# A change to a kernel

A Trainium2 kernel in raw Bass. Each change is traced through the code before it is run; then its result is given, and at the end why.

## The inputs

From the reference program:

~~~python
kernel_name = 'mk_seq_preln_d1_jaxref_r4_c3c013'
~~~

The reference program's inputs, by name, type and shape:

~~~text
L0_attn_x: float32 [4, 2048, 512]
L0_attn_time_maa_k: float32 [1, 1, 512]
L0_attn_time_maa_v: float32 [1, 1, 512]
L0_attn_time_maa_r: float32 [1, 1, 512]
L0_attn_time_maa_g: float32 [1, 1, 512]
L0_attn_time_decay: float32 [32, 1]
L0_attn_time_faaaa: float32 [32, 1]
L0_attn_Wr: float32 [512, 512]
L0_attn_Wk: float32 [512, 512]
L0_attn_Wv: float32 [512, 512]
L0_attn_Wg: float32 [512, 512]
L0_attn_Wo: float32 [512, 512]
L0_attn_gamma: float32 [512]
L0_attn_beta: float32 [512]
L0_ffn_W0: float32 [2048, 512]
L0_ffn_bias0: float32 [2048]
L0_ffn_W1: float32 [512, 2048]
L0_ffn_bias1: float32 [512]
~~~

## The kernel

This version passes the check below. Parts that the changes do not touch are left out, as marked.

~~~python
from contextlib import ExitStack
import numpy as np
import concourse.bass as bass
from concourse import mybir
F32, F16, I32, U16 = mybir.dt.float32, mybir.dt.float16, mybir.dt.int32, mybir.dt.uint16
ALU = mybir.AluOpType
ACT = mybir.ActivationFunctionType
AX = mybir.AxisListType
P = 128
C = 512
H, N = 32, 16
G = C // P
HID = 2048
Q = 64
BT, NT = 256, 2
# ... lines 16 to 31 left out
def rsqrt_step(eng, k, done, at, x, y, t):
# ... lines 33 to 36 left out
    elif k == 1:
        op = eng.tensor_scalar(y.bitcast(I32), t.bitcast(I32), -1.0, float(RSQRT_MAGIC), ALU.mult, ALU.add)
    elif k % 3 == 2:
        op = eng.tensor_tensor(t, y, y, ALU.mult)
    elif k % 3 == 0:
# ... lines 42 to 45 left out
PASSES = ((0, 0), (0, 1), (1, 0))
STACK_PER = 16 * 3
STEADY = 3
# ... lines 49 to 55 stand in the diff
SQRT_BIAS = 0x1FC00000
POW2_PER = 7
def piece(n, place):
    return PIECES * n + PREPARED_AT[n].index(place) if n < 2 and place in PREPARED_AT[n] else None
def rows(t):
    return slice(P * t, P * t + P)
def by_head(ap):
    return ap.rearrange("p (h d) -> p h d", h=H)
def program(nc, ctx, a, consts, x, out, wd, nb):
    def sb(name, shape, dt=F32, own=ctx):
        return own.enter_context(nc.sbuf_tensor(name, shape, dt))
    def ps(name, shape, dt=F32):
        return ctx.enter_context(nc.psum_tensor(name, shape, dt))
    def sem(name):
        return ctx.enter_context(nc.semaphore(name))
# ... lines 71 to 76 left out
    ident = sb("ident", [P, P])
    WT = sb("WT", [P, 5, 2, G, C], F16)
    rho = sb("rho", [P, 5])
# ... lines 80 to 109 left out
    mix = sb("mix", [P, 2, 2, G, BT], F16)
    B = ps("B", [P, C])
    YT = ps("YT", [P, 3, C])
    Y = YT[:, 0:2, :]
    T32 = YT[:, 2, :]
    s_ident, s_const, s_maa, s_tin, s_b = (sem(f"s_{v}") for v in ("ident", "const", "maa", "tin", "b"))
    s_xa, s_st, s_kx, s_rx = (sem(f"s_{v}") for v in ("xa", "st", "kx", "rx"))
    s_raw = [sem(f"s_raw{t}") for t in range(PIECES)]
    s_stash = [sem(f"s_stash{t}") for t in range(PIECES)]
    s_psq, s_pm, s_pall, s_pscl, s_ptr, s_phi, s_plo = (
        sem(f"s_{v}") for v in ("psq", "pm", "pall", "pscl", "ptr", "phi", "plo"))
    s_ones = sem("s_ones")
    s_xr = [sem(f"s_xr{t}") for t in range(2)]
    s_vbd = [sem(f"s_vbd{t}") for t in range(NT)]
    s_w = [sem(f"s_w{t}") for t in range(RING)]
    s_e0, s_n, s_x, s_t = (sem(f"s_{v}") for v in ("e0", "n", "x", "t"))
    s_bn, s_va, s_rs, s_mean, s_xn, s_X, s_xT, s_carry, s_dx, s_mix, s_mh, s_ml = (
        sem(f"s_{v}") for v in ("bn", "va", "rs", "mean", "xn", "X", "xT", "carry", "dx", "mix", "mh", "ml"))
    s_xw, s_xwT = sem("s_xw"), sem("s_xwT")
    s_yw, s_ywT = sem("s_yw"), sem("s_ywT")
    s_pK, s_pR, s_pG, s_pV, s_kh, s_kl, s_rh, s_rl = (
        sem(f"s_{v}") for v in ("pK", "pR", "pG", "pV", "kh", "kl", "rh", "rl"))
    s_vh, s_vl, s_vw, s_vwh, s_vwl, s_kN, s_tg, s_gT = (
        sem(f"s_{v}") for v in ("vh", "vl", "vw", "vwh", "vwl", "kN", "tg", "gT"))
    s_sc, s_am, s_ah, s_al, s_av, s_in, s_kv, s_km, s_S, s_wsf, s_Sh, s_Sl, s_yi, s_y = (
        sem(f"s_{v}") for v in ("sc", "am", "ah", "al", "av", "in", "kv", "km", "S", "wsf", "Sh", "Sl", "yi", "y"))
    s_ylo = sem("s_ylo")
    s_sq, s_gs, s_gn, s_yn, s_yT, s_af, s_yg, s_ygh, s_ygl, s_Wo, s_x1, s_zero = (
        sem(f"s_{v}") for v in ("sq", "gs", "gn", "yn", "yT", "af", "yg", "ygh", "ygl", "Wo", "x1", "zero"))
    s_fbn, s_xh, s_fx, s_up, s_h, s_dn, s_e, s_o = (
        sem(f"s_{v}") for v in ("fbn", "xh", "fx", "up", "h", "dn", "e", "o"))
# ... lines 141 to 153 left out
    def of_rows(first, last):
        return slice(int(first > ROWS), 1 + int(last == LATER))
# ... lines 156 to 161 left out
        at = of_rows(first, last)
# ... lines 163 to 166 left out
    def dve_power_half(eng, n, k):
# ... lines 168 to 172 left out
        at = slice(EDGES[first], EDGES[last + 1])
        rsqrt_step(eng, k, s_rs, powers(n), rs_a[:, at], rs_r[:, at], rs_t[:, at])
    def dve_last_powers(eng, kind):
# ... lines 176 to 179 left out
        at = slice(EDGES[kind], EDGES[kind + 1])
# ... lines 181 to 183 left out
        at = of_rows(*has(n))
        eng.wait_ge(s_rs, powers(n) + RSQRT_STEPS)
        eng.scalar_tensor_tensor(out=rs_n[:, at, :], in0=mv[:, at, :, 0], scalar=-1.0,
                                 in1=rs_r[:, :].rearrange("p (k c) -> p k c", k=2)[:, at, 0:NT],
                                 op0=ALU.mult, op1=ALU.mult).then_inc(s_mean, 1)
    def dve_dx(eng, n):
        eng.wait_ge(s_xT, NT * (n + 1))
        eng.wait_ge(s_carry, n + 1)
        eng.tensor_tensor(dx[:, :, :], xnT[:, :, 0:BT], xnT[:, :, 1:BT + 1], ALU.subtract).then_inc(s_dx, 1)
# ... lines 193 to 208 left out
    def act_xT(eng, n):
# ... lines 210 to 213 left out
        for t in range(NT):
            eng.wait_ge(s_X, NT * n + t + 1)
            src = T32 if t else B[:, :]
            eng.activation(xnT[:, :, 1 + P * t:1 + P * t + P], src.rearrange("p (g t) -> p g t", g=G),
                           ACT.Copy).then_inc(s_xT, 1)
# ... lines 219 to 230 left out
    def act_x_join(eng, n):
# ... lines 232 to 235 left out
        src = x_wordsT.rearrange("p (h t g k) -> p h g t k", h=2, t=NT, g=G)
        dst = halves(xnT[:, :, 1:BT + 1]).rearrange("p g (t k) h -> p h g t k", t=NT)
        for h in range(2):
            eng.activation(dst[:, h], src[:, h], ACT.Copy).then_inc(s_xT, 1)
    def act_mix_hi(eng, n, m):
# ... lines 241 to 243 left out
        elif due(2 * n):
            eng.wait_ge((s_pV, s_pG)[m], 2 * n)
        eng.activation(mix[:, m % 2, 0, :, :], mixf[:, m % 2, :, :], ACT.Copy).then_inc(s_mh, 1)
    def mix_lo(eng, n, m):
        eng.wait_ge(s_mh, 4 * n + m + 1)
        eng.tensor_tensor(mix[:, m % 2, 1, :, :], mixf[:, m % 2, :, :], mix[:, m % 2, 0, :, :],
                          ALU.subtract).then_inc(s_ml, 1)
    def pe_X(eng, n, t):
        eng.wait_ge(s_xn, NT * n + t + 1)
        dst = T32 if t else B
        for g in range(G):
            tr = eng.transpose(dst[:, rows(g)], xa[:, t, rows(g)], ident[:, :])
        tr.then_inc(s_X, 1)
# ... lines 257 to 274 left out
    def act_piece_square(eng, n, j, squares):
        q = PIECES * n + j
        eng.wait_ge(s_raw[j], 16 * (n + 1))
        if due(q):
            eng.wait_ge(s_psq, q)
        eng.activation(squares, raw_piece(j), ACT.Square, accum_out=f_sum[:, q:q + 1]).then_inc(s_psq, 1)
    def dve_power(eng, k, done, at, most, root, scale):
        if k > 0:
            eng.wait_ge(done, at + k)
        if k == 0:
            op = eng.tensor_scalar(root, most, 1e-24, None, ALU.max)
        elif k == 1:
            op = eng.tensor_scalar(root.bitcast(I32), root.bitcast(I32), 1, None, ALU.logical_shift_right)
        elif k == 2:
            op = eng.tensor_scalar(root.bitcast(I32), root.bitcast(I32), 1.0, float(SQRT_BIAS), ALU.mult, ALU.add)
        elif k == 3:
            op = eng.tensor_scalar(root.bitcast(I32), root.bitcast(I32), EXP_BITS, None, ALU.bitwise_and)
        elif k == 4:
            op = eng.reciprocal(scale, root)
        elif k == 5:
            op = eng.tensor_scalar(scale, scale, KS, None, ALU.mult)
# ... lines 296 to 308 stand in the diff
        mine = tabs[:, 3 * Q + 2:3 * Q + 10]
        ep = sb("ep", [P, NT * 8], F32, own)
        up = sb("up", [P, NT * 8], F32, own)
        un = sb("un", [P, H], F32, own)
        en = sb("en", [P, H], F32, own)
        en_mine = sb("en_mine", [P, G, 8], F32, own)
# ... lines 315 to 325 stand in the diff
            return 16 * G if u in (K_, R_) else 16
        def load(eng, u):
            if u in (K_, R_):
                source = weights[u].rearrange("(b q e) c -> b e q c", b=G, q=4)
                for b in range(G):
                    eng.dma_start(raw[:, u, b, :], source[b]).then_inc(landed[u], 16)
            else:
                eng.dma_start(raw[:, u, :, :], weights[u].rearrange("(b p) c -> p b c", p=P)).then_inc(landed[u], 16)
        def act_square(eng, u):
            eng.wait_ge(landed[u], full(u))
            if due(ORDER.index(u)):
# ... lines 337 to 356 stand in the diff
                eng.activation(WT[:, u, 0, 2 * half:2 * half + 2, :], tp[at % 3], ACT.Identity,
                               scale=scl[:, u:u + 1]).then_inc(s_hi, 1)
# ... lines 359 to 368 stand in the diff
                eng.activation(wmask[:, q, :], dist, ACT.Exp, scale=ep[:, q:q + 1]).then_inc(s_x, 1)
        def act_fades(eng):
# ... lines 371 to 374 left out
        def dve_ep(eng):
            eng.wait_ge(s_e0, 1)
            for p in range(2):
                half = slice(Q * p, Q * p + Q)
                eng.tensor_scalar(ep[half, :], en[half, p:H:2], -1.0, None, ALU.mult).then_inc(s_ep, 1)
        def dve_exponents(eng):
            eng.wait_ge(s_tab, 48)
            eng.tensor_scalar(wb[:, :], en[:, :], ages[:, 0:1], None, ALU.mult).then_inc(s_n, 1)
            eng.tensor_scalar(wk[:, :], en[:, :], ages[:, 1:2], None, ALU.mult).then_inc(s_n, 1)
            for p in range(2):
                half = slice(Q * p, Q * p + Q)
# ... lines 386 to 396 left out
        def dve_tables_rest(eng):
# ... lines 398 to 406 left out
            eng.memset(flag[:, :], 1.0).then_inc(s_t, 1)
            eng.wait_ge(s_t, 7)
# ... lines 409 to 414 stand in the diff
            eng.wait_ge(s_t, 10)
            eng.reciprocal(gn_eps[:, :], gn_eps[:, :]).then_inc(s_t, 1)
# ... lines 417 to 420 left out
            eng.tensor_scalar(half_rho_g[:, :], rho[:, G_:G_ + 1], 0.5 / KS, None, ALU.mult).then_inc(s_t, 1)
            eng.tensor_tensor(out_scale[:, :], rho[:, G_:G_ + 1], rho[:, O_:O_ + 1], ALU.mult).then_inc(s_t, 1)
# ... lines 423 to 425 left out
        with nc.Block() as block:
            @block.sync
            def _(eng):
                eng.dma_start(xa[:, :, :], x_rows(x, 0)).then_inc(s_xa, 16)
                eng.dma_start(ident[:, :], consts["ident"]).then_inc(s_ident, 16)
                load(eng, K_)
# ... lines 432 to 434 left out
                load(eng, R_)
                eng.dma_start(centring[:, :], consts["centring"]).then_inc(s_const, 16)
                for u in (V_, G_, O_):
# ... lines 438 to 443 left out
                              allow_slow_non_contiguous=True).then_inc(s_b, 16)
                eng.dma_start(b1[:, :], a["L0_ffn_bias1"].partition_broadcast(P)).then_inc(s_b, 16)
# ... lines 446 to 471 stand in the diff
                eng.dma_start(tabs[:, :], consts["tabs"]).then_inc(s_tab, 16)
                eng.dma_start(un[:, :], bonus.rearrange("h o -> (h o)").partition_broadcast(P)).then_inc(s_tab, 16)
# ... lines 474 to 478 left out
                eng.wait_ge(s_tab, 48)
                eng.activation(en[:, :], en[:, :], ACT.Exp).then_inc(s_e0, 1)
                act_exps(eng, 0)
                act_square(eng, K_)
                act_norm(eng, 0)
                act_exps(eng, 1)
                act_xT(eng, 0)
                act_hi(eng, K_)
# ... lines 487 to 507 stand in the diff
                    dve_stats(eng, 0, t)
                dve_ep(eng)
                for t in range(NT):
                    dve_mean_var(eng, 0, t)
                dve_row_var(eng, -1)
                for k in range(RSQRT_STEPS):
                    dve_power_half(eng, -1, k)
# ... lines 515 to 538 stand in the diff
    rT = sb("rT", [P, 2, G, BT], F16)
    kx = sb("kx", [P, 4, G, BT], F16)
    rx = sb("rx", [P, 4, G, BT], F16)
# ... lines 542 to 558 left out
    f_bn = sb("f_bn", [P, NT, 6])
    xh = sb("xh", [P, NT, C], F16)
    xT = sb("xT", [P, NT, G, P], F16)
    e16 = sb("e16", [P, NT, C], F16)
    sc = ps("sc", [P, 2, C])
    F = ps("F", [P, 2, C])
    x_words = att32[:, :, :].rearrange("p a c -> p (a c)").bitcast(U16)
    x_wordsT = att[:, 0, :, :].rearrange("p a c -> p (a c)").bitcast(U16)
    y_words = ygT[:, :, :].rearrange("p g t -> p (g t)").bitcast(U16)
    y_wordsT = y[:, :, :].rearrange("p t c -> p (t c)").bitcast(U16)
    def gate_at(n, half):
# ... lines 570 to 576 left out
    def pe_piece_mean(eng, k):
        eng.wait_ge(s_ones, 1)
        eng.wait_ge(s_kl, 2 * k + 2)
        if k == 0:
            eng.wait_ge(s_psq, PIECES)
            sums = f_sum[:, 0:PIECES]
        else:
            eng.wait_ge(s_pm, 1)
            sums = f_most[:, :]
        eng.matmul(piece_mean[:, 0:1] if k else piece_mean, mean_of, sums, start=True, stop=True).then_inc(s_pall, 1)
    def dve_piece_most(eng):
        eng.wait_ge(s_psq, 2 * PIECES)
        eng.tensor_reduce(f_most[:, :], f_sum[:, PIECES:2 * PIECES], AX.X, ALU.max).then_inc(s_pm, 1)
    def dve_piece_scale(eng, k):
        eng.wait_ge(s_pall, k + 1)
        at = slice(PIECES, PIECES + 1) if k else slice(0, PIECES)
        most = piece_mean[:, 0:1] if k else piece_mean
        for i in range(POW2_PER):
            dve_power(eng, i, s_pscl, POW2_PER * k, most, f_rho[:, at], f_scl[:, at])
    def piece_scale(q):
        k = q // PIECES
        at = q if q < PIECES else PIECES
        return f_scl[:, at:at + 1], POW2_PER * k + POW2_PER - 1
    def pe_prepare(eng, n, place):
        q = piece(n, place)
        if q is None:
            return
        j = q % PIECES
# ... lines 605 to 610 stand in the diff
                    src = raw_piece(j)[:, C * i + P * b:C * i + P * b + P]
                else:
                    src = raw_piece(j)[:, 2 * P * b + P * i:2 * P * b + P * i + P]
                tr = eng.transpose(F[:, i, rows(b)], src, ident[:, :])
        tr.then_inc(s_ptr, 1)
    def act_prepare(eng, n, place):
# ... lines 617 to 623 left out
        eng.activation(parts_of(q % PIECES)[:, :, 0:C], F[:, :, :], ACT.Identity, scale=scale).then_inc(s_phi, 1)
    def dve_prepare(eng, n, place):
# ... lines 626 to 632 left out
        eng.scalar_tensor_tensor(out=parts[:, :, C:2 * C], in0=F[:, :, :], scalar=scale, in1=parts[:, :, 0:C],
                                 op0=ALU.mult, op1=ALU.subtract).then_inc(s_plo, 1)
# ... lines 635 to 638 left out
    def pe_project_T(eng, out, w, n, m, half):
        for gg in range(2):
            g = 2 * half + gg
            for i, (a, b) in enumerate(PASSES):
                for kk in range(G):
                    mm = eng.matmul(out[:, gg * BT:(gg + 1) * BT], WT[:, w, a, kk, rows(g)],
# ... lines 645 to 649 left out
    def pe_K(eng, n, half):
        if due(n):
            eng.wait_ge(s_am, 8 * (n - 1) + 7 + half)
        pe_project_T(eng, sc[:, half, :], K_, n, 0, half).then_inc(s_pK, 1)
    def pe_R(eng, n, half):
        if half == 0:
            if due(n - 1):
                eng.wait_ge(s_x1, NT * (n - 1))
            pe_project_T(eng, B, R_, n, 1, 0).then_inc(s_pR, 1)
        else:
            if due(NT * n):
                eng.wait_ge(s_y, NT * n)
            pe_project_T(eng, T32, R_, n, 1, 1).then_inc(s_pR, 1)
# ... lines 663 to 668 stand in the diff
                                start=(i == 0 and kk == 0), stop=(i == 2 and kk == G - 1))
        mm.then_inc(s_pV, 1)
    def pe_yT(eng, n):
# ... lines 672 to 676 left out
        if n == 1:
            eng.wait_ge(s_pscl, POW2_PER + 1)
        for t in range(NT):
            eng.wait_ge(s_yn, NT * p + t + 1)
            for g in range(G):
                tr = eng.transpose(sc[:, t, rows(g)], y[:, t, rows(g)], ident[:, :])
            tr.then_inc(s_yT, 1)
    def pe_scores(eng, n, c):
# ... lines 685 to 691 left out
        for x in range(2):
            if c:
                eng.wait_ge(s_am, 8 * n + 2 * (c - 1) + x + 1)
            for gg in range(2):
                g = 2 * x + gg
                for q in range(4):
                    for p in range(2):
                        head = slice(Q * p, Q * p + Q)
# ... lines 700 to 724 left out
    def pe_from_state(eng, n, t):
# ... lines 726 to 730 left out
        for g in range(G):
            for i, (a, b) in enumerate(PASSES):
                for cc in range(2):
                    at = P * t + Q * cc
                    mm = eng.matmul(Y[Q * cc:Q * cc + Q, 1, rows(g)], rT[:, a, g, at:at + Q],
                                    Shl[:, cc, b, rows(g)], start=(i == 0), stop=(i == 2))
                    if g == G - 1 and i == 2:
                        mm.then_inc(s_in, 1)
    def pe_kv(eng, n, t, ahead):
        if t == 0:
            if ahead:
                eng.wait_ge(s_xT, NT * (n + 2))
# ... lines 743 to 751 left out
        for g in range(G):
            for i, (a, b) in enumerate(PASSES):
                for cc in range(2):
                    part = slice(Q * cc, Q * cc + Q)
                    dst = Y[:, 1, rows(g)] if cc else T32[:, rows(g)]
                    mm = eng.matmul(dst, kN[part, a, g, t, :], vw[part, t, b, rows(g)],
# ... lines 758 to 760 left out
    def pe_G(eng, n, half, ahead):
        if half == 0:
            pe_mixed(eng, n, 3)
            eng.wait_ge(s_rl, 2 * n + 1)
            if ahead:
                eng.wait_ge(s_xT, NT * (n + 1) + 1)
        else:
            eng.wait_ge(s_gT, 2 * n + 1)
        pe_project_T(eng, B, G_, n, 3, half).then_inc(s_pG, 1)
    def pe_Wo(eng, n, t):
# ... lines 771 to 779 left out
        for i, (a, b) in enumerate(PASSES):
            for kk in range(G):
                mm = eng.matmul(B[:, :], yg[:, a, kk, rows(t)], WT[:, O_, b, kk, :],
                                start=(i == 0 and kk == 0), stop=(i == 2 and kk == G - 1))
        mm.then_inc(s_Wo, 1)
    def up_place(f, j):
        return Y[:, j % 2, :] if f >= nb - 2 else F[:, j % 2, :]
    def pe_up(eng, n, j):
        f = n - 2
        use = UNITS * f + j
        eng.wait_ge(s_w[use % RING], 16 * (use // RING + 1))
        if j == 0:
            eng.wait_ge(s_fx, 16 * (f + 1))
        if j >= 2:
            eng.wait_ge(s_h, NH * f + 2 * (j - 2) + 2)
        elif f == nb - 2:
            eng.wait_ge(s_y, NT * nb)
        elif f == nb - 1:
            eng.wait_ge(s_h, NH * f)
        elif due(f):
            eng.wait_ge(s_e, NT * (f - 1) + j + 1)
        else:
            eng.wait_ge(s_plo, 2 * PIECES)
        for i in range(2):
            for a in range(2):
                for kk in range(G):
                    mm = eng.matmul(up_place(f, j)[:, i * BT:(i + 1) * BT],
                                    ring[:, use % RING, i, a * C + kk * P:a * C + (kk + 1) * P], xT[:, :, kk, :],
                                    start=(kk == 0 and a == 0), stop=(kk == G - 1 and a == 1))
        mm.then_inc(s_up, 1)
    LAST_PARTS = ((0, 0, C, 2), (1, 0, C // 2, 1), (1, C // 2, C // 2, 1))
    def last_place(t, at, width):
        return sc[:, 0, 0:width] if at else F[:, t, at:at + width]
    def pe_last_down(eng):
        f = nb - 1
        eng.wait_ge(s_h, NH * nb)
        for t, at, width, count in LAST_PARTS:
            for j in range(4, 8):
# ... lines 818 to 820 left out
                for i in range(2):
                    k = 2 * j + i
                    for a in range(2):
                        mm = eng.matmul(last_place(t, at, width), hT[:, k, rows(t)],
# ... lines 825 to 827 left out
    def pe_down_of_last(eng, j):
# ... lines 829 to 832 left out
        for i in range(2):
            k = 2 * j + i
            for t, at, width, _ in LAST_PARTS:
# ... lines 836 to 839 left out
                for a in range(2):
                    mm = eng.matmul(last_place(t, at, width), hT[:, k, rows(t)],
# ... lines 842 to 844 left out
    def pe_down(eng, f, j):
# ... lines 846 to 852 left out
        for i in range(2):
            k = 2 * j + i
            for t in range(NT):
                if k == 0 and f == nb - 2:
                    eng.wait_ge(s_e, NT * (f - 1) + t + 1)
                elif k == 0:
                    eng.wait_ge(s_h, NH * (f + 1) - 2 * (NT - 1 - t))
                for a in range(2):
                    mm = eng.matmul(F[:, t, :], hT[:, k, rows(t)], ring[:, use % RING, i, a * C:(a + 1) * C],
                                    start=(k == 0 and a == 0), stop=(k == NH - 1 and a == 1))
        mm.then_inc(s_dn, 1)
    def pe_next_X(eng, n):
        eng.wait_ge(s_rl, 2 * n + 1)
        pe_X(eng, n + 1, 0)
        eng.wait_ge(s_rl, 2 * n + 2)
        pe_X(eng, n + 1, 1)
    def pe_after_attention(eng, n):
        for j in range(4, 8):
            pe_down(eng, n - 3, j)
# ... lines 872 to 880 stand in the diff
    def pe_step(eng, n):
        att_n, tail, ff, ahead, late = in_step(n)
# ... lines 883 to 891 left out
        if late:
# ... lines 893 to 895 left out
        if late:
# ... lines 897 to 900 left out
        if late:
            pe_down(eng, n - 3, 6)
        if att_n:
            pe_R(eng, n, 1)
            pe_prepare(eng, n, "R1")
# ... lines 906 to 917 stand in the diff
        if att_n:
            pe_V(eng, n, 1)
            pe_prepare(eng, n, "V1")
        if ff:
            pe_up(eng, n, 1)
        if tail and not y_by_dma(n - 1):
            pe_yT(eng, n)
        if ff:
            pe_up(eng, n, 2)
        if att_n:
            pe_prepare(eng, n, "X1")
        if ff:
            pe_up(eng, n, 3)
# ... lines 931 to 935 left out
        if ff:
            pe_up(eng, n, 4)
# ... lines 938 to 940 left out
        if ff:
            pe_up(eng, n, 5)
# ... lines 943 to 945 left out
        if ff:
            pe_up(eng, n, 6)
# ... lines 948 to 952 left out
        if ff:
            pe_up(eng, n, 7)
# ... lines 955 to 958 left out
        if ff:
# ... lines 960 to 963 left out
        if ff:
# ... lines 965 to 967 left out
        if ff:
# ... lines 969 to 972 left out
        if ff:
            pe_down(eng, n - 2, 3)
    def dve_lo(eng, projected, dst, half):
        g2 = slice(2 * half, 2 * half + 2)
        return eng.scalar_tensor_tensor(out=dst[:, 1, g2, :], in0=projected.rearrange("p (g t) -> p g t", g=2),
                                        scalar=1.0 / KS, in1=dst[:, 0, g2, :], op0=ALU.mult, op1=ALU.subtract)
    def dve_K_lo(eng, n, half):
        eng.wait_ge(s_kh, 2 * n + half + 1)
        dve_lo(eng, sc[:, half, :], kT, half).then_inc(s_kl, 1)
    def dve_R_lo(eng, n, half):
        eng.wait_ge(s_rh, 2 * n + half + 1)
        dve_lo(eng, T32 if half else B[:, :], rT, half).then_inc(s_rl, 1)
# ... lines 985 to 994 left out
        at = NT + H * t
        eng.tensor_tensor(by_head(y[:, t, :]), by_head(y[:, t, :]),
                          rs_r[:, at:at + H].unsqueeze(2).to_broadcast([P, H, N]), ALU.mult).then_inc(s_yn, 1)
    def dve_gated(eng, n):
        eng.wait_ge(s_af, G * (n + 1))
        for half in range(2):
            g2 = slice(2 * half, 2 * half + 2)
            eng.tensor_tensor(ygT[:, g2, :], ygT[:, g2, :], gT[:, gate_at(n, half), :, :], ALU.mult).then_inc(s_yg, 1)
    def dve_residual(eng, n, t):
        eng.wait_ge(s_xr[n % 2], 16 * (n // 2 + 1))
        eng.wait_ge(s_Wo, NT * n + t + 1)
        eng.scalar_tensor_tensor(out=x1[:, n % 2, t, :], in0=B[:, :], scalar=out_scale[:, 0:1],
# ... lines 1007 to 1031 left out
    def dve_weights_lo(eng, n, c):
        for x in range(2):
            eng.wait_ge(s_ah, 8 * n + 2 * c + x + 1)
            eng.tensor_tensor(att[:, c % 2, 1, C * x:C * x + C], att32[:, x, :], att[:, c % 2, 0, C * x:C * x + C],
                              ALU.subtract).then_inc(s_al, 1)
    def dve_state(eng, n, c):
        eng.wait_ge(s_kv, NCH * n + c + 1)
        dst = kv[:, :].rearrange("p (g c) -> p g c", g=G)
        src = (Y[:, 1, :] if c % 2 else T32).rearrange("p (g c) -> p g c", g=G)
        mask = headmask[:, :].unsqueeze(1).to_broadcast([P, G, P])
        if c < NCH - 1:
            eng.tensor_tensor(dst, src, mask, ALU.mult).then_inc(s_km, 1)
# ... lines 1044 to 1061 left out
        at = gate_at(n, half)
        eng.scalar_tensor_tensor(out=gT[:, at, :, :], in0=gT[:, at, :, :], scalar=1.0,
                                 in1=B[:, :].rearrange("p (g t) -> p g t", g=2),
                                 op0=ALU.add, op1=ALU.mult).then_inc(s_gT, 1)
    def dve_take_y(eng, n, t):
# ... lines 1067 to 1076 left out
        dst = y[:, t, :].rearrange("p (k q d) -> p k q d", k=2, q=8)
        sums = yi[:, :].rearrange("p (k q d) -> p k q d", k=2, q=8)
        eng.tensor_tensor(sums, halves[:, :, :, 1, :], sums, ALU.add).then_inc(s_ylo, 1)
        eng.wait_ge(s_ylo, NT * n + t + 1)
        eng.tensor_tensor(dst, halves[:, :, :, 0, :], sums, ALU.add).then_inc(s_y, 1)
# ... lines 1082 to 1098 left out
        for i, (t, at, width, count) in enumerate(LAST_PARTS):
# ... lines 1100 to 1133 left out
        for half in range(2):
# ... lines 1135 to 1190 left out
    def dve_step(eng, n):
        att_n, tail, ff, ahead, late = in_step(n)
# ... lines 1193 to 1204 left out
            for _ in range(min(count, len(mixes))):
                dve_mix(eng, n, *mixes.pop(0))
# ... lines 1207 to 1212 stand in the diff
            if tail:
                dve_variance(eng, n - 1, 1)
            if ahead:
# ... lines 1216 to 1221 stand in the diff
            mixing(1)
            if tail:
# ... lines 1224 to 1228 left out
            for k in range(RSQRT_STEPS):
                dve_power_half(eng, n, k)
                if att_n:
                    if k == 1 and not early:
                        dve_K_lo(eng, n, 0)
                    elif k == 6:
                        dve_K_lo(eng, n, 1)
                    elif k == 8 and not early:
# ... lines 1237 to 1243 left out
        if n > nb:
            dve_e(eng, n - 3)
# ... lines 1246 to 1257 stand in the diff
            dve_vw(eng, n, 0)
            if ahead:
# ... lines 1260 to 1265 stand in the diff
            dve_V_lo(eng, n, 1)
            dve_prepare(eng, n, "V1")
# ... lines 1268 to 1309 left out
    def act_project_hi(eng, projected, at, dst, half, src, made):
        eng.wait_ge(projected, at)
        eng.activation(dst[:, 0, 2 * half:2 * half + 2, :], src.rearrange("p (g t) -> p g t", g=2), ACT.Copy,
# ... lines 1313 to 1318 left out
    def act_R_hi(eng, n, half):
# ... lines 1320 to 1322 left out
        act_project_hi(eng, s_pR, 2 * n + half + 1, rT, half, T32 if half else B[:, :], s_rh)
    def act_V_hi(eng, n, t):
# ... lines 1325 to 1327 left out
        eng.activation(vN[:, t, 0, :, :].rearrange("p a (q d) -> p a q d", d=N),
                       Y[:, t, :].rearrange("p (q a d) -> p a q d", a=2, d=N), ACT.Copy, scale=1.0 / KS).then_inc(s_vh, 1)
# ... lines 1330 to 1334 left out
    def act_gated(eng, n):
# ... lines 1336 to 1338 left out
        for g in range(G):
            dst = ygT[:, g, :].rearrange("p (t i) -> p t i", t=NT)
            eng.activation(dst, dst if y_by_dma(n) else sc[:, :, rows(g)], ACT.Identity, bias=bet[:, g:g + 1],
# ... lines 1342 to 1348 left out
    def act_y_join(eng, n):
        eng.wait_ge(s_ywT, 16 * (n + 2 - STEADY))
        src = y_wordsT.rearrange("p (h t g k) -> p h g t k", h=2, t=NT, g=G)
        dst = halves(ygT[:, :, :]).rearrange("p g (t k) h -> p h g t k", t=NT)
        for h in range(2):
            eng.activation(dst[:, h], src[:, h], ACT.Copy).then_inc(s_yT, 1)
    def act_gated_hi(eng, n):
# ... lines 1356 to 1358 left out
        for t in range(NT):
            eng.activation(yg[:, 0, :, rows(t)], ygT[:, :, rows(t)], ACT.Copy).then_inc(s_ygh, 1)
# ... lines 1361 to 1378 left out
    def act_square(eng, n, t):
        eng.wait_ge(s_y, NT * n + t + 1)
        eng.activation(ysq[:, :], y[:, t, :], ACT.Square).then_inc(s_sq, 1)
# ... lines 1382 to 1385 left out
        at = EDGES[LATER]
# ... lines 1387 to 1403 left out
    def act_steady(eng, n, ahead):
# ... lines 1405 to 1443 left out
        act_square(eng, n, 0)
# ... lines 1445 to 1447 left out
        if ahead:
            act_square(eng, n, 1)
    def act_after_attention(eng, n):
        act_fnorm(eng, n - 2)
        act_square(eng, n - 1, 1)
# ... lines 1453 to 1460 left out
    def act_step(eng, n):
        att_n, tail, ff, ahead, late = in_step(n)
# ... lines 1463 to 1465 left out
        if n == nb:
            act_after_attention(eng, n)
# ... lines 1468 to 1481 stand in the diff
            act_mix_hi(eng, n, 2)
            act_K_hi(eng, n, 1)
        if ff:
# ... lines 1485 to 1496 stand in the diff
            act_prepare(eng, n, "R1")
            act_V_hi(eng, n, 0)
# ... lines 1499 to 1501 left out
        if ff:
# ... lines 1503 to 1507 left out
        if ff:
# ... lines 1509 to 1511 left out
        if ff:
            act_gelu(eng, n, 2)
        if ff and not att_n:
# ... lines 1515 to 1518 left out
        if ff and att_n:
# ... lines 1520 to 1526 left out
        if ff:
# ... lines 1528 to 1533 left out
        if ff:
# ... lines 1535 to 1540 left out
        if ff:
# ... lines 1542 to 1544 left out
        if ff:
            act_gelu(eng, n, 7)
        if att_n:
            act_weights_hi(eng, n, 2)
            act_prepare(eng, n, "sc2")
            act_square(eng, n, 0)
            if n == 0:
                act_piece_square(eng, 1, 0, squares)
                act_piece_square(eng, 1, 1, squares)
            act_state_hi(eng, n, 2)
            if n == 0:
                act_piece_square(eng, 1, 2, squares)
            act_weights_hi(eng, n, 3)
            act_prepare(eng, n, "sc3")
            if n == 0:
                act_piece_square(eng, 1, 3, squares)
            act_state_hi(eng, n, 3)
            if n == 0:
                act_piece_square(eng, 1, 4, squares)
            act_square(eng, n, 1)
    def pool_gated_lo(eng, n):
        for t in range(NT):
            eng.wait_ge(s_ygh, NT * n + t + 1)
            eng.tensor_tensor(yg[:, 1, :, rows(t)], ygT[:, :, rows(t)], yg[:, 0, :, rows(t)],
                              ALU.subtract).then_inc(s_ygl, 1)
    def pool_state_lo(eng, n, c):
        eng.wait_ge(s_Sh, NCH * n + c + 1)
        b = (c + 1) % 2
        eng.tensor_tensor(Shl[:, b, 1, :], S[:, :], Shl[:, b, 0, :], ALU.subtract).then_inc(s_Sl, 1)
# ... lines 1574 to 1577 left out
    def pool_step(eng, n):
        att_n, tail, ff, ahead, late = in_step(n)
        if late and n < nb + 2:
            pool_o(eng, n - 3)
        if att_n:
            for t in range(NT):
                eng.wait_ge(s_vwh, NT * n + t + 1)
                eng.tensor_tensor(vw[:, t, 1, :], vw32[:, :], vw[:, t, 0, :], ALU.subtract).then_inc(s_vwl, 1)
# ... lines 1586 to 1604 left out
    def sp_stack(eng, dst, src, which, landed):
        for i in range(3):
            eng.dma_start(dst[i:P:4, :, :, :], src[:, PASSES[i][which], :, :]).then_inc(landed, 16)
# ... lines 1608 to 1618 left out
    def sp_fx(eng, f):
        eng.wait_ge(s_xh, NT * (f + 1))
        if due(f):
            eng.wait_ge(s_up, 8 * f)
        eng.dma_start_transpose(xT[:, :, :, :].rearrange("p t g c -> p (t g) c"),
                                xh[:, :, :].rearrange("p t c -> p (t c)")).then_inc(s_fx, 16)
# ... lines 1625 to 1637 left out
    def sp_steady(eng, n, ahead):
# ... lines 1639 to 1642 left out
        sp_fx(eng, n - 2)
# ... lines 1644 to 1666 left out
    def sp_step(eng, n):
        att_n, tail, ff, ahead, late = in_step(n)
# ... lines 1669 to 1672 left out
        if n > nb and ff:
            sp_fx(eng, n - 2)
# ... lines 1675 to 1682 stand in the diff
            sp_k_tokens(eng, n)
        if late:
# ... lines 1685 to 1689 left out
        if late:
# ... lines 1691 to 1695 left out
        if late and n < nb + 2:
# ... lines 1697 to 1703 left out
        if ff:
# ... lines 1705 to 1709 left out
        if ff:
# ... lines 1711 to 1718 left out
        if ff:
# ... lines 1720 to 1742 left out
        if ff:
# ... lines 1744 to 1815 left out
~~~

## The check

Each version is built for the chip and then run in the instruction-level simulator with its race detector on. The run must end, and the outputs must be finite and agree with the reference within bounds. A version can fail by a data race, a semaphore race, a deadlock, NaN or inf, wrong values, a read of memory that it has not written, or a refusal by the build. The simulator fills memory that was never written with NaN and refuses most reads of bytes that still belong to an earlier tile.

## Change 1, to the kernel above

~~~diff
--- before.py
+++ after.py
@@ -49,7 +49,6 @@
 BY_DMA = STEADY + 1
 K_, R_, V_, G_, O_ = range(5)
 ORDER = (K_, R_, V_, G_, O_)
-TOGETHER = ((K_,), (R_,), (V_, G_, O_))
 PIECES = 8
 PREPARED_AT = (("R1", "V0", "V1", "G0", "sc1", "G1", "sc2", "sc3"),
                ("V0", "V1", "X1", "G0", "sc1", "G1", "sc2", "sc3"))
@@ -296,13 +295,21 @@
         else:
             op = eng.tensor_scalar(root, root, 1.0 / KS, None, ALU.mult)
         op.then_inc(done, 1)
+    scl = sb("scl", [P, 5])
+    s_wlo = sem("s_wlo")
+    def dve_weight_lo(eng, u, half, src):
+        at = 2 * ORDER.index(u) + half
+        eng.wait_ge(s_wlo, at)
+        two = slice(2 * half, 2 * half + 2)
+        eng.scalar_tensor_tensor(out=WT[:, u, 1, two, :], in0=src, scalar=scl[:, u:u + 1],
+                                 in1=WT[:, u, 0, two, :], op0=ALU.mult, op1=ALU.subtract).then_inc(s_wlo, 1)
     def prepare():
         own = ctx.enter_context(ExitStack())
         raw = sb("raw", [P, 5, G, C], F32, own)
         centring = sb("centring", [P, P], F32, own)
         junk = sb("junk", [P, G * C], F32, own)
         sums = sb("sums", [P, 5], F32, own)
-        scl = sb("scl", [P, 5], F32, own)
+        means = sb("means", [P, P], F32, own)
         tabs = sb("tabs", [P, 3 * Q + 2 + 8], F32, own)
         dist, after, same = (tabs[:, Q * k:Q * k + Q] for k in range(3))
         ages = tabs[:, 3 * Q:3 * Q + 2]
@@ -315,11 +322,11 @@
         ec = sb("ec", [P, G], F32, own)
         diag = sb("diag", [P, NT * 8, Q], F32, own)
         tp4 = own.enter_context(nc.psum_tensor("tp4", [P, 2, 2, C], F32))
-        tp = (tp4[:, 0, :, :], tp4[:, 1, :, :], Y)
+        tp = (tp4[:, 1, :, :], tp4[:, 0, :, :], Y)
         landed = [own.enter_context(nc.semaphore(f"landed{u}")) for u in range(5)]
-        s_tab, s_sum, s_all, s_tr, s_hi, s_lo = (
-            own.enter_context(nc.semaphore(f"s_{v}")) for v in ("tab", "sum", "all", "tr", "hi", "lo"))
-        s_scl = [own.enter_context(nc.semaphore(f"s_scl{u}")) for u in range(len(TOGETHER))]
+        s_tab, s_means, s_sum, s_all, s_tr, s_hi = (
+            own.enter_context(nc.semaphore(f"s_{v}")) for v in ("tab", "means", "sum", "all", "tr", "hi"))
+        s_scl = [own.enter_context(nc.semaphore(f"s_scl{u}")) for u in ORDER]
         s_ep = own.enter_context(nc.semaphore("s_ep"))
         nq = NT * 8
         def full(u):
@@ -337,20 +344,21 @@
                 eng.wait_ge(s_sum, ORDER.index(u))
             eng.activation(junk[:, :], raw[:, u, :, :].rearrange("p b c -> p (b c)"), ACT.Square,
                            accum_out=sums[:, u:u + 1]).then_inc(s_sum, 1)
-        def columns(together):
-            return slice(together[0], together[-1] + 1)
-        def pool_most(eng, k):
-            at = columns(TOGETHER[k])
-            eng.wait_ge(s_sum, ORDER.index(TOGETHER[k][-1]) + 1)
-            eng.partition_all_reduce(sums[:, at], sums[:, at], P, bass.bass_isa.ReduceOp.max).then_inc(s_all, 1)
-        def dve_scale(eng, k):
-            at = columns(TOGETHER[k])
-            eng.wait_ge(s_all, k + 1)
+        def pe_mean(eng, u):
+            eng.wait_ge(s_means, 1)
+            eng.wait_ge(s_sum, ORDER.index(u) + 1)
+            if u == R_:
+                eng.wait_ge(s_xT, 1)
+            if u != K_:
+                eng.wait_ge(s_scl[ORDER[ORDER.index(u) - 1]], 1)
+            eng.matmul(B[:, u:u + 1], means[:, :], sums[:, u:u + 1], start=True, stop=True).then_inc(s_all, 1)
+        def dve_scale(eng, u):
+            at = slice(u, u + 1)
+            eng.wait_ge(s_all, ORDER.index(u) + 1)
             for i in range(POW2_PER - 1):
-                dve_power(eng, i, s_scl[k], 0, sums[:, at], rho[:, at], scl[:, at])
-            eng.wait_ge(s_scl[k], POW2_PER - 1)
+                dve_power(eng, i, s_scl[u], 0, B[:, at], rho[:, at], scl[:, at])
         def act_hi(eng, u):
-            eng.wait_ge(s_scl[min(u, len(TOGETHER) - 1)], POW2_PER - 1)
+            eng.wait_ge(s_scl[u], POW2_PER - 1)
             for half in range(2):
                 at = 2 * ORDER.index(u) + half
                 eng.wait_ge(s_tr, at + 1)
@@ -359,10 +367,8 @@
         def dve_lo(eng, u):
             for half in range(2):
                 at = 2 * ORDER.index(u) + half
-                two = slice(2 * half, 2 * half + 2)
                 eng.wait_ge(s_hi, at + 1)
-                eng.scalar_tensor_tensor(out=WT[:, u, 1, two, :], in0=tp[at % 3], scalar=scl[:, u:u + 1],
-                                         in1=WT[:, u, 0, two, :], op0=ALU.mult, op1=ALU.subtract).then_inc(s_lo, 1)
+                dve_weight_lo(eng, u, half, tp[at % 3])
         def act_exps(eng, half):
             eng.wait_ge(s_ep, 2)
             for q in range(nq // 2 * half, nq // 2 * (half + 1)):
@@ -409,6 +415,8 @@
             eng.memset(flag[:, 0:nb + 1:T // BT], 0.0).then_inc(s_t, 1)
         def dve_factors(eng):
             eng.wait_ge(s_t, 8)
+            for u in ORDER:
+                eng.wait_ge(s_scl[u], POW2_PER - 1)
             eng.tensor_tensor(gn_eps[:, :], rho[:, K_:K_ + 1], rho[:, R_:R_ + 1], ALU.mult).then_inc(s_t, 1)
             eng.wait_ge(s_t, 9)
             eng.tensor_tensor(gn_eps[:, :], gn_eps[:, :], rho[:, V_:V_ + 1], ALU.mult).then_inc(s_t, 1)
@@ -446,26 +454,41 @@
             @block.tensor
             def _(eng):
                 eng.wait_ge(s_ident, 16)
-                for u in ORDER:
-                    eng.wait_ge(landed[u], full(u))
-                    if u == V_:
-                        eng.wait_ge(s_const, 16)
-                    for half in range(2):
-                        at = 2 * ORDER.index(u) + half
-                        if at >= 3:
-                            eng.wait_ge(s_lo, at - 2)
-                        for i in range(2):
-                            for b in range(G):
-                                dst = tp[at % 3][:, i, rows(b)]
-                                src = raw[:, u, b, rows(2 * half + i)]
-                                if u == V_:
-                                    tr = eng.matmul(dst, src, centring[:, :], start=True, stop=True)
-                                else:
-                                    tr = eng.transpose(dst, src, ident[:, :])
-                        tr.then_inc(s_tr, 1)
-                    if u == K_:
-                        for t in range(NT):
-                            pe_X(eng, 0, t)
+                def transposes(u, half):
+                    if half == 0:
+                        eng.wait_ge(landed[u], full(u))
+                        if u == V_:
+                            eng.wait_ge(s_const, 16)
+                    at = 2 * ORDER.index(u) + half
+                    if at >= 3:
+                        eng.wait_ge(s_wlo, at - 2)
+                    for i in range(2):
+                        for b in range(G):
+                            dst = tp[at % 3][:, i, rows(b)]
+                            src = raw[:, u, b, rows(2 * half + i)]
+                            if u == V_:
+                                tr = eng.matmul(dst, src, centring[:, :], start=True, stop=True)
+                            else:
+                                tr = eng.transpose(dst, src, ident[:, :])
+                    tr.then_inc(s_tr, 1)
+                transposes(K_, 0)
+                transposes(K_, 1)
+                pe_mean(eng, K_)
+                eng.wait_ge(s_scl[K_], 1)
+                for t in range(NT):
+                    pe_X(eng, 0, t)
+                transposes(R_, 0)
+                pe_mean(eng, R_)
+                transposes(R_, 1)
+                transposes(V_, 0)
+                pe_mean(eng, V_)
+                transposes(V_, 1)
+                pe_mean(eng, G_)
+                transposes(G_, 0)
+                transposes(G_, 1)
+                transposes(O_, 0)
+                pe_mean(eng, O_)
+                transposes(O_, 1)
             @block.scalar
             def _(eng):
                 eng.dma_start(en[:, :], decay.rearrange("h o -> (h o)").partition_broadcast(P)).then_inc(s_tab, 16)
@@ -487,21 +510,18 @@
                 act_square(eng, R_)
                 act_mix_hi(eng, 0, 0)
                 act_fades(eng)
+                act_square(eng, V_)
                 act_hi(eng, R_)
-                act_square(eng, V_)
                 act_square(eng, G_)
+                act_hi(eng, V_)
                 act_square(eng, O_)
                 act_mix_hi(eng, 0, 1)
-                act_hi(eng, V_)
-                for j in range(2):
-                    act_piece_square(eng, 0, j, junk[:, 0:2 * C])
                 act_hi(eng, G_)
                 act_hi(eng, O_)
-                act_piece_square(eng, 0, 2, junk[:, 0:2 * C])
+                act_piece_square(eng, 0, 0, junk[:, 0:2 * C])
             @block.gpsimd
             def _(eng):
-                for k in range(len(TOGETHER)):
-                    pool_most(eng, k)
+                eng.memset(means[:, :], 1.0 / P).then_inc(s_means, 1)
             @block.vector
             def _(eng):
                 for t in range(NT):
@@ -515,24 +535,26 @@
                 dve_row_mean(eng, -1)
                 eng.memset(xnT[:, :, 0:1], 0.0).then_inc(s_carry, 1)
                 dve_exponents(eng)
-                dve_scale(eng, 0)
+                dve_scale(eng, K_)
                 dve_tables(eng)
                 eng.wait_ge(s_maa, 64)
                 dve_dx(eng, 0)
                 for g in range(G):
                     dve_mix(eng, 0, 0, g)
                 dve_lo(eng, K_)
-                dve_scale(eng, 1)
+                dve_scale(eng, R_)
                 for g in range(G):
                     dve_mix(eng, 0, 1, g)
                 mix_lo(eng, 0, 0)
                 dve_lo(eng, R_)
+                dve_scale(eng, V_)
+                dve_lo(eng, V_)
+                dve_scale(eng, G_)
                 dve_tables_rest(eng)
-                dve_scale(eng, 2)
+                dve_scale(eng, O_)
                 mix_lo(eng, 0, 1)
                 dve_factors(eng)
-                for u in (V_, G_, O_):
-                    dve_lo(eng, u)
+                dve_lo(eng, G_)
         own.close()
     prepare()
     kT = sb("kT", [P, 2, G, BT], F16)
@@ -605,6 +627,8 @@
         eng.wait_ge(s_raw[j], 16 * (n + 1))
         if due(q):
             eng.wait_ge(s_plo, q)
+        else:
+            eng.wait_ge(s_wlo, 10)
         for i in range(2):
             for b in range(G):
                 if n == 0:
@@ -663,6 +687,8 @@
     def pe_V(eng, n, t):
         if due(NT * n):
             eng.wait_ge(s_yi if t else s_y, NT * n)
+        elif t == 0:
+            eng.wait_ge(s_wlo, 9)
         for i, (a, b) in enumerate(PASSES):
             for kk in range(G):
                 mm = eng.matmul(Y[:, t, :], mix[:, 0, a, kk, rows(t)], WT[:, V_, b, kk, :],
@@ -872,9 +898,10 @@
         for j in range(2):
             pe_up(eng, n, j)
         pe_yT(eng, n)
-        for j in range(2, 8):
+        for j in range(2, 7):
             pe_up(eng, n, j)
         pe_Wo(eng, n, 0)
+        pe_up(eng, n, 7)
         pe_Wo(eng, n, 1)
         for j in range(4):
             pe_down(eng, n - 2, j)
@@ -906,12 +933,14 @@
         if late:
             pe_down(eng, n - 3, 7)
         if att_n:
-            if n < 2:
-                pe_piece_mean(eng, n)
+            if n == 0:
+                pe_piece_mean(eng, 0)
             pe_mixed(eng, n, 2)
             pe_V(eng, n, 0)
             if n < STEADY:
                 pe_next_X(eng, n)
+            if n == 1:
+                pe_piece_mean(eng, 1)
             pe_prepare(eng, n, "V0")
         if ff:
             pe_up(eng, n, 0)
@@ -1207,6 +1236,8 @@
         if n <= nb + 1:
             if early:
                 mixing(G)
+            if n == 0:
+                dve_weight_lo(eng, O_, 0, Y)
             if ahead:
                 dve_stats(eng, n + 1, 0)
             mixing(1)
@@ -1216,6 +1247,8 @@
                 dve_stats(eng, n + 1, 1)
             if att_n and early:
                 dve_K_lo(eng, n, 0)
+            if n == 0:
+                dve_weight_lo(eng, O_, 1, F[:, :, :])
             if ahead:
                 for t in range(NT):
                     dve_mean_var(eng, n + 1, t)
@@ -1246,12 +1279,10 @@
         if att_n:
             if n == 0:
                 dve_piece_scale(eng, 0)
-            if n == 1:
-                dve_piece_most(eng)
             dve_R_lo(eng, n, 0)
             dve_R_lo(eng, n, 1)
             if n == 1:
-                dve_piece_scale(eng, 1)
+                dve_piece_most(eng)
             dve_prepare(eng, n, "R1")
             if late:
                 dve_e(eng, n - 3)
@@ -1260,6 +1291,8 @@
                 dve_carry(eng, n + 1)
             eng.tensor_scalar(wsf[:, :], ws[:, :], flag[:, n + 1:n + 2], None, ALU.mult).then_inc(s_wsf, 1)
             dve_V_lo(eng, n, 0)
+            if n == 1:
+                dve_piece_scale(eng, 1)
             dve_prepare(eng, n, "V0")
             mix_lo(eng, n, 3)
             dve_vw(eng, n, 1)
@@ -1468,14 +1501,14 @@
             return
         squares = xh[:, :, :].rearrange("p t c -> p (t c)")
         if n == 0:
-            for j in range(3, 6):
+            for j in range(1, 3):
                 act_piece_square(eng, 0, j, squares)
         if n == 1:
             act_piece_square(eng, 1, 5, squares)
         if att_n:
             act_K_hi(eng, n, 0)
         if n == 0:
-            act_piece_square(eng, 0, 6, squares)
+            act_piece_square(eng, 0, 3, squares)
         if n == 1:
             act_piece_square(eng, 1, 6, squares)
         if att_n:
@@ -1485,12 +1518,17 @@
             act_fnorm(eng, n - 2)
         if att_n:
             if n == 0:
-                act_piece_square(eng, 0, 7, squares)
+                act_piece_square(eng, 0, 4, squares)
+                act_piece_square(eng, 0, 5, squares)
             if n == 1:
                 act_piece_square(eng, 1, 7, squares)
             act_R_hi(eng, n, 0)
             act_mix_hi(eng, n, 3)
+            if n == 0:
+                act_piece_square(eng, 0, 6, squares)
             act_R_hi(eng, n, 1)
+            if n == 0:
+                act_piece_square(eng, 0, 7, squares)
         if ahead:
             act_norm(eng, n + 1)
         if att_n:
@@ -1675,8 +1713,11 @@
         if late:
             sp_weights(eng, use)
             sp_weights(eng, use + 1)
+        if n == nb:
+            sp_fx(eng, n - 2)
+        if late:
             sp_weights(eng, use + 2)
-        if n <= nb and ff:
+        if n < nb and ff:
             sp_fx(eng, n - 2)
         if att_n:
             sp_kx(eng, n)
~~~

### Trace

1. Hunks in order.
 - Constants: `TOGETHER` goes.
 - `scl` and `s_wlo` move to `ctx`; new `dve_weight_lo`; `means` [P,P] F32 (512 B per partition) joins `own`.
 - `tp` swaps its first two entries; `s_scl` becomes five semaphores; `s_lo` and its old users go.
 - `pool_most` becomes `pe_mean` into `B[:, u:u+1]`; `dve_scale` is per weight and loses its final wait; `act_hi` waits on `s_scl[u]`.
 - `dve_factors` gains five waits; the PE, ACT, Pool and DVE streams of the preparation are reordered.
 - O_'s low halves move into `dve_step` at n=0; `pe_prepare` and `pe_V` gain `s_wlo` waits.
 - `pe_after_attention` puts up 7 behind `pe_Wo` 0; `pe_piece_mean(1)`, `dve_piece_most` and `dve_piece_scale(1)` move later; piece squares spread out; `sp_fx` at n == nb moves earlier.

2. PSUM places. B is 1 bank, YT 3, tp4 4: all 8 banks. After `own.close()`, `sc` and `F` (2 banks each) must take tp4's place in order: sc over `tp4[:, 0]`, F over `tp4[:, 1]`. The new tp is therefore (F, sc, Y). By `at % 3`: K 0,1 use F, sc; R 2,3 use Y, F; V 4,5 use sc, Y; G 6,7 use F, sc; O 8,9 use Y, F. The deferred calls `dve_weight_lo(eng, O_, 0, Y)` and `(O_, 1, F[:, :, :])` name the right banks, with [P,2,512] shapes on all operands. One PSUM tensor input is legal for VectorE.

3. Who could overwrite Y or F before those deferred reads? The first Y write is `pe_V(0, 0)`, now behind `eng.wait_ge(s_wlo, 9)`: halves 0..8 done. F is first written by `pe_prepare(0, "R1")`, piece 0, whose else branch waits `s_wlo` 10. pe_R half 1 uses T32, pe_K uses sc, and pe_up starts only at later n. G1's sc is read by `dve_lo(eng, G_)` inside the Block. The old code read half 9 from `tp4[:, 0]`, sc's place, at the Block's end, and `pe_K(0)` shows no wait of its own for it; that passing version rested on the Block's end ordering the engines, and the new one rests on it in the same place. The Block's own code is not printed.

4. Are the operands of the deferred calls alive? `scl` is in `ctx`; `WT` hi is written by `act_hi(O_)` inside the Block. The wait `s_wlo >= 8` then `>= 9` is met by K, R, V and G's eight increments plus the first O. WT's low O part is read by pe_Wo, after PE has already waited for 10.

5. B in the preparation. PE: `pe_mean(K_)` writes column 0, then `eng.wait_ge(s_scl[K_], 1)`, so DVE's operation 0, the only one reading `most`, is done before `pe_X(0,0)` writes B. `pe_mean(R_)` waits `s_xT` 1, so ACT has copied B. V, G and O each wait `s_scl` of the previous weight at 1. No two engines meet in the bank. `start=True` clears only bits, and no group is open in B.

6. `means` is written by Pool, then `s_means` 1 guards the matmul. Matmul [128x128] by N=1 in fp32 has a precedent in `pe_piece_mean` with `f_most`. The statistic changes from maximum to mean. `scl` and `rho` still come from one power-of-two root, so the scale cancels; the hi/lo split only needs fp16 range, and mean against maximum of 2048-element row sums shifts it little for ordinary weights. KS is not printed.

7. Removed wait at the end of `dve_scale`: who reads `scl` or `rho` on DVE unguarded? `dve_lo` waits `s_hi`, which ACT gives only after `s_scl[u]` 6. `dve_factors` now waits all five at 6. Operations 0..5 give exactly POW2_PER-1 = 6. The hidden body of `dve_tables` is not seen to use rho.

8. Deadlock in the preparation, run by hand. PE: tr 1,2; mean K needs s_sum 1 (ACT, after `act_exps(0)`, which needs DVE's early `dve_ep`). DVE scale K; PE pe_X; ACT xT and hi K; DVE dx, lo K (s_wlo 2). PE R0 (no s_wlo wait), mean R needs s_sum 2, R1 needs s_wlo 1. ACT squares V before hi R, so s_sum 3 does not wait for R. DVE scale R, lo R (s_wlo 4). PE V0 needs 2, V1 needs 3. DVE scale V, lo V (6); ACT squares G before hi V, so mean G's s_sum 4 arrives. PE G0 needs 4, G1 5, O0 6, mean O needs s_sum 5, O1 needs 7. DVE scale O needs only mean O, which precedes O1; then lo G gives 7 and 8. ACT hi O gets s_tr 10. It ends at s_wlo 8.

9. Slot reuse: transposes at `at` wait `s_wlo` at-2, so half at-3 in the same place has had its low part read, and low follows `s_hi`. `junk`: piece square 0 follows `act_hi(O_)`, whose `s_scl[O_]` needs s_sum 5, so O's square has finished writing.

10. Piece squares at n=0: 0 in the Block, then 1,2 / 3 / 4,5 / 6 / 7, eight in order. `pe_piece_mean(0)` needs `s_psq` 8, and square 7 now follows `act_mix_hi(0,3)` and `act_R_hi(0,1)`. DVE blocks at `dve_piece_scale(0)` before `dve_R_lo`. Is there a cycle? R_hi needs only pe_R, which PE issues before the mean. `mix_hi(3)` needs DVE's `dve_mix` of m=3 from before that point; the visible `mixing` calls stand there, though some are left out. No printed line closes a cycle.

11. PE waiting for s_wlo 10 at "R1": before O half 1, DVE needs `dve_stats(1, ·)`, mixes and possibly `dve_K_lo(0,0)`, whose pe_K precedes pe_R on PE. ACT's K_hi waits only loaded pieces first. No cycle follows.

12. n=1: PE runs V0, next_X(1) (needs s_rl 4), then the mean (needs s_pm and s_kl 4). DVE runs R_lo, R_lo, `piece_most`, V_lo 0, `piece_scale(1)`, then prepare "V0". next_X precedes most's consumer and needs only R_lo, and of PE's work V_lo 0 needs pe_V(1,0), issued before the mean. `PREPARED_AT[1]` starts at "V0", so "R1" returns at once. The next sc writer shown, pe_yT, waits `s_pscl` 8, after the mean has been read.

13. n == nb: up 7 now follows `pe_Wo(n,0)`. A cycle would need ACT to issue gelu 7 before the gated output; those ACT lines and pe_Wo's waits are left out. Up 7 needs `s_h` for j=5, which ups 2..6 have fed; it writes a Y half, while Wo writes B. `sp_fx` ahead of the third weight load waits for xh of block nb-2, which `act_fnorm`, first in `act_after_attention`, makes; a dependence on that load is not visible.

14. Weighing: no fault follows from the printed lines. The riskiest new accesses are the deferred O reads of Y and F, closed by `eng.wait_ge(s_wlo, 9)` and `eng.wait_ge(s_wlo, 10)`. What remains open is a possible deadlock around up 7 and pe_Wo in unseen lines. The forecast is a pass.

Verdict before the run: it passes the check (chance of passing: 75 in 100).

### Result

The version read memory that it had not written, or went out of bounds.

~~~text
RuntimeError: Attempt to read data for psum tensor F (id: 5) accessed memory that's potentially conflicting with
  - tp4 (line 324, 
~~~

## Trying a fix

The message, cut after `line 324, `, refuses a read through `F` of bytes that still belong to `tp4`. For weight O half 1, `at` is 9 and `9 % 3` is 0, so `transposes(O_, 1)` writes `tp4[:, 1]`. Then `own.close()` frees `tp4`, and `F` is allocated over it. The deferred `dve_weight_lo(eng, O_, 1, F[:, :, :])` reads those bytes before any write through `F`. Step 2 matched the banks but not the owning tensor; `s_wlo` 10 orders PE behind the read and cannot change the owner. The deferred read of `Y` is sound, because `Y` outlives `prepare()`. A repair needs one tensor for the write and the read. Allocating `sc` and `F` before `prepare()` supplies it; keeping a handle to the freed `tp4` would leave two overlapping tensors.

~~~diff
--- before.py
+++ after.py
@@ -110,4 +110,6 @@
     B = ps("B", [P, C])
     YT = ps("YT", [P, 3, C])
+    sc = ps("sc", [P, 2, C])
+    F = ps("F", [P, 2, C])
     Y = YT[:, 0:2, :]
     T32 = YT[:, 2, :]
@@ -322,6 +324,5 @@
         ec = sb("ec", [P, G], F32, own)
         diag = sb("diag", [P, NT * 8, Q], F32, own)
-        tp4 = own.enter_context(nc.psum_tensor("tp4", [P, 2, 2, C], F32))
-        tp = (tp4[:, 1, :, :], tp4[:, 0, :, :], Y)
+        tp = (F[:, :, :], sc[:, :, :], Y)
         landed = [own.enter_context(nc.semaphore(f"landed{u}")) for u in range(5)]
         s_tab, s_means, s_sum, s_all, s_tr, s_hi = (
@@ -583,6 +584,4 @@
     xT = sb("xT", [P, NT, G, P], F16)
     e16 = sb("e16", [P, NT, C], F16)
-    sc = ps("sc", [P, 2, C])
-    F = ps("F", [P, 2, C])
     x_words = att32[:, :, :].rearrange("p a c -> p (a c)").bitcast(U16)
     x_wordsT = att[:, 0, :, :].rearrange("p a c -> p (a c)").bitcast(U16)
~~~

Half 9 is now written and read as `F`, so no earlier tensor owns its bytes. PSUM still totals eight banks: `B` 1, `YT` 3, `sc` 2, `F` 2, and no semaphore or order changes. The remaining risks are a left-out use of `tp4` and a second fault that the refusal hid, such as a deadlock around `pe_up(eng, n, 7)` and `pe_Wo`. Neither shows in the printed lines, so a pass is expected. Chance of passing: 85 in 100.

The patched version passed the check.

The run confirms that one live `F` for write and read passes; the patched version was not run on a chip. The patch removes the refused read and keeps every deferred call and wait of the change. If the banks are handed out in order, the patched program uses the same banks behind the same waits as the failing one; then only the owner of the bytes differs, and the patch quiets the check without changing what a chip would do. `sc` and `F` now hold their four banks during the preparation too, when `tp4` held four anyway. Moving `sc` was not tested alone, and the left-out lines around `pe_up(eng, n, 7)` were only run, not read.

## Why change 1 failed

The rule that decides the case is the stated check: most reads of bytes still belonging to an earlier tile are refused. Before the change the low halves of O_ were made inside the preparation's Block, through `tp[at % 3]`, before `own.close()`, so the tensor that was written was also the tensor that was read.

If the 8 banks are handed out in order, `F` in the failing version lay over `tp4[:, 1]`, so a chip would likely have read the intended data: the Trainium skill's page "PSUM — Partial Sum Buffer" says that nothing resets PSUM data within a process. Not run on a chip.

The trace in hindsight. Steps 2 and 3 list the places and waits rightly; what they lack is the owner of the bytes. Step 2 stops at the equality of banks, and step 3 asks only who could overwrite them. Step 3 even found that the first write through `F` waits for `s_wlo` 10, but did not conclude that nothing is written under that name before the deferred read. The printed text showed it: `tp4` is entered on `own`, `own.close()` stands before `F = ps("F", [P, 2, C])`, and the check "refuses most reads of bytes that still belong to an earlier tile".

Step 14 repeated the error by closing the riskiest access with `eng.wait_ge(s_wlo, 10)`: that wait keeps a new writer of `F` away and thereby guarantees that the read finds only tp4's data. Step 4 checked that `scl` and `WT` live on but not the PSUM source. Step 12 says that next_X "needs only R_lo", but `pe_X` also waits for `s_xn`; this has no part in the failure. The possible deadlock around up 7 and `pe_Wo` is not borne out: the patched version keeps that order and passes.

To carry over. When a change defers a read past the close of the scope that owned the written tensor, check that the tensor being read is still open and is the one through which those bytes were written, not merely that a later allocation lands on the same bank.
